# A change to a kernel

A Trainium2 kernel in raw Bass. Each change is traced through the code before it is run; then its result is given, and at the end why.

## The inputs

From the reference program:

~~~python
kernel_name = 'mk_xattn_ffn_d1_seqx_r8_c1ec95'
~~~

The reference program's inputs, by name, type and shape:

~~~text
x: float32 [32, 64, 256]
ctx_1024: float32 [32, 64, 128]
fside_BxSx2_0: float32 [32, 64, 2]
L0_xattn_Wq: float32 [256, 256]
L0_xattn_Wkv: float32 [128, 512]
L0_xattn_Wout: float32 [256, 256]
L0_xattn_bout: float32 [256]
L0_ffn_gate_weight: float32 [64, 256]
L0_ffn_gate_up_proj: float32 [64, 192, 256]
L0_ffn_down_proj: float32 [64, 256, 96]
~~~

## The kernel

This version passes the check below. Parts that the changes do not touch are left out, as marked.

~~~python
import math
import numpy as np
import concourse.bass as bass
from concourse import mybir
from contextlib import ExitStack
F32 = mybir.dt.float32
BF16 = mybir.dt.bfloat16
I32 = mybir.dt.int32
U32 = mybir.dt.uint32
ALU = mybir.AluOpType
ACT = mybir.ActivationFunctionType
AX = mybir.AxisListType
P = 128
BATCH, SEQ, DIM, CTX = 32, 64, 256, 128
HEADS, HD = 32, 8
EXPERTS, INNER, TOPK = 64, 96, 4
TOKENS = BATCH * SEQ
# ... lines 18 to 23 stand in the diff
SCALE = 1.0 / math.sqrt(HD)
TWO_PI = 2.0 * math.pi
ROW = DIM + 4
COL_DEST, COL_W, COL_EXP = DIM, DIM + 1, DIM + 2
HALF = P // 2
# ... lines 29 to 34 left out
C_ID, C_HM, C_IOTA, C_DEST, C_TRI, C_END = 0, 128, 136, 200, 204, 332
class Chain:
    def __init__(self, eng, sem, base=0):
        self.eng, self.sem, self.base, self.n = eng, sem, base, 0
    def after(self, instruction):
        self.n += 1
        instruction.then_inc(self.sem, 1)
    def sync(self):
        self.eng.wait_ge(self.sem, self.base + self.n)
def reached(eng, sem, value):
    if not isinstance(value, int) or value > 0:
        eng.wait_ge(sem, value)
def build(nc, x_d, ctxT_d, pos_d, wq_d, wk_d, wv_d, wo_d, bout_d, gate_d, gu_d, w2_d, const_d, blank_d, out_d):
# ... lines 48 to 51 left out
    with ctx:
        def sb(name, shape, dt=F32):
            return ctx.enter_context(nc.sbuf_tensor(name, shape, dt))
        def sem(name):
            return ctx.enter_context(nc.semaphore(name))
# ... lines 57 to 60 left out
        wo_sb = sb("wo_sb", [P, 2, DIM])
        gate_sb = sb("gate_sb", [P, 2, EXPERTS])
        bout_sb = sb("bout_sb", [P, DIM])
# ... lines 64 to 75 stand in the diff
        trig = sb("trig", [P, 2, TILES, 4])
        nsin = sb("nsin", [P, TILES, 4])
        x_all = sb("x_all", [P, TILES, DIM])
        shared = sb("shared", [P, 14400])
        used = [0, 0]
        def part(phase, *dims):
            n = int(np.prod(dims))
            view = shared[:, used[phase - 1]:used[phase - 1] + n]
            used[phase - 1] += n
# ... lines 85 to 95 stand in the diff
        k_cos = part(1, DIM)
        k_sin = part(1, DIM)
        k_rot = part(1, DIM)
        q_sb = part(1, DIM)
# ... lines 100 to 107 stand in the diff
        probT = part(1, 2, PPG, P)
# ... lines 109 to 154 stand in the diff
        gu_now = part(2, NW, 2, 4 * INNER)
        ids = sb("ids", [1, SUBS], I32)
        xbT = part(2, NW, 2, P)
# ... lines 158 to 165 left out
        bank = [ctx.enter_context(nc.psum_tensor(f"bank{i}", [P, 512], F32)) for i in range(8)]
        ps_q, ps_kv, ps_o, ps_c = bank[0], bank[1], bank[6], bank[7]
        ps_s, ps_t = bank[2:4], bank[4:6]
        o_view = ps_o[:, 0:PAIRS * 2 * (HD + 1)].rearrange("p (h d) -> p h d", d=HD + 1)
        RANK = 256 + EXPERTS
        pp_xT, pp_gu, pp_hT, pp_y = bank[0:2], bank[2:4], bank[4:6], bank[6:8]
        const_in = sem("const_in"); weights_in = sem("weights_in"); later_in = sem("later_in"); pos_in = sem("pos_in")
        first_in = sem("first_in"); second_in = sem("second_in"); rest_in = sem("rest_in")
        ctx_in = [sem(f"ctx_in{p}") for p in range(2)]
        consts_ready = sem("consts_ready"); dve_const = sem("dve_const")
# ... lines 176 to 199 stand in the diff
        passed = sem("passed")
        ids_in = sem("ids_in")
# ... lines 202 to 216 left out
        def alone(eng):
            eng.sem_inc(passed, 1)
# ... lines 219 to 225 left out
        def pipeline(eng, step, total=None, full=0):
# ... lines 227 to 234 left out
            for i in range(5):
                n = run(i, i % 2, i // 2, stages(i), total)
                total = total + n if total is not None else None
            start = total
            with eng.Fori(2, TILES // 2 - 1) as twos:
                base = None if start is None else twos * (2 * full) + (start - 4 * full)
# ... lines 241 to 243 left out
            total = None if start is None else start + full * (TILES - 6)
            for i in range(TILES - 1, TILES + 5):
                n = run(i, i % 2, i // 2, stages(i), total)
                total = total + n if total is not None else None
        block = ctx.enter_context(nc.Block())
        @block.sync
        def _(sp):
            tiles = x_d.rearrange("(t p) d -> p t d", p=P)
            sp.dma_start(x_all[:, 0:1], tiles[:, 0:1]).then_inc(first_in, 16)
# ... lines 253 to 262 left out
            sp.dma_start(blank[:], blank_d).then_inc(later_in, 16)
            sp.dma_start(x_all[:, 2:TILES], tiles[:, 2:TILES]).then_inc(rest_in, 16)
            sp.wait_ge(later_in, 16 * 4)
            view = rows_d.rearrange("(b p) c -> p b c", p=P)
            for k in range(8):
                reached(sp, kv_done, k // 2 + 1)
                sp.dma_start(view[:, k * INIT:(k + 1) * INIT, :],
                             blank[:].unsqueeze(1).to_broadcast([P, INIT, ROW])).then_inc(blank_rows, 16)
# ... lines 271 to 274 left out
            for p in range(2):
                sp.wait_ge(scattered[p], 16 * TOPK * TILES // 2)
            with nc.allow_non_contiguous_dma(reason="one column's number of each half block"):
                sp.dma_start(ids[:], rows_d.rearrange("(n r) c -> r n c", r=HALF)[0:1, :, COL_EXP].bitcast(I32)).then_inc(ids_in, 16)
            loads = rows_d.rearrange("(g j p) c -> g p j c", p=P, j=2)
            def load_rows(rnd, u):
# ... lines 281 to 284 left out
                sp.dma_start(xb[:, u], loads[bass.ds(rnd * NG + u, 1)].rearrange("g p j c -> (g p) j c")).then_inc(xb_in[u], 16)
            def load_down(rnd, u):
                duo = rnd * NG + u
                experts = duo_experts(mybir.EngineType.SP, duo)
                for j in range(2):
                    n, b = (2 * u + j) % NB, duo * 2 + j
                    reached(sp, y_done, (b - NB + 1) * 2)
                    for h in range(2):
                        sp.dma_start(w2_sb[:, n, h, :],
                                     w2_d[bass.ds(experts[2 * j + h], 1)].rearrange("e i d -> (e i) d")).then_inc(w2_in[n], 16)
# ... lines 295 to 312 left out
            for j in range(0, TILES, 2):
                sp.dma_start(res[:, j], res_tok[j * P:(j + 1) * P]).then_inc(res_in[j], 16)
# ... lines 315 to 332 stand in the diff
                s, c, o = (x[:].rearrange("p (h c two) -> p h c two", c=4, two=2) for x in (src, cos_part, sin_part))
                g.tensor_tensor(c, s, cos, ALU.mult)
                g.tensor_tensor(o[:, :, :, 0], s[:, :, :, 1], sin_e, ALU.mult)
                g.tensor_tensor(o[:, :, :, 1], s[:, :, :, 0], sin_o, ALU.mult).then_inc(parts_ready, 1)
                pool.wait_ge(parts_ready, i + 1)
                g.tensor_tensor(out[:], cos_part[:], sin_part[:], ALU.add).then_inc(ready, 1)
            def dispatch(q, ks):
                for k in ks:
                    g.indirect_dma_start(rows_d, bass.IndirectOffsetOnAxis(ap=slot_i[:, q, k:k + 1], axis=0),
                                         rows[:, q, k, :], None).then_inc(scattered[q], 16)
            def step(i, p, half, on):
                if "E" in on:
                    pool.wait_ge(rowvals_ready, i - 4)
                    alone(pool)
                    pool.wait_ge(slot_ready, i - 4)
# ... lines 348 to 359 stand in the diff
                    rotate(i, k_sb, k_cos, k_sin, k_rot, kparts_ready, k_ready)
                    pool.wait_ge(q_in, i + 1)
                    reached(pool, qT_done, i)
# ... lines 363 to 389 stand in the diff
                    pool.wait_ge(yb_ready, rnd * (2 * NG) + (u + 1))
                    alone(pool)
                    g.indirect_dma_start(
                        res_d, bass.IndirectOffsetOnAxis(ap=xb[:, u // 2, u % 2, COL_DEST:COL_DEST + 1].bitcast(I32), axis=0),
                        yb[:, u % NB, :], None, bounds_check=TOKENS * TOPK - 1, oob_is_err=False).then_inc(y_scattered[u % NB], 16)
        @block.scalar
        def _(act):
# ... lines 397 to 417 stand in the diff
                q = 1 - p
                if "L" in on:
                    reached(act, kv_done, i)
                    act.dma_start(ctxT[:, q, :], ctxT_d[:, bass.ds((i + 1) * P, P)]).then_inc(ctx_in[q], 16)
                if "V" in on:
                    exp_group(i - 2, 3)
                if "R" in on:
                    if not isinstance(i, int) or i >= 6:
                        act.wait_ge(scattered[p], 16 * TOPK * (half + -2))
                    act.wait_ge(xh2_ready, i - 3)
                    for k in range(2):
                        a.copy(rows[:, p, k, 0:DIM], xh2[:, p, :])
                if "A" in on:
                    act.wait_ge(kv_done, i + 1)
                    reached(act, kparts_ready, i)
                    a.copy(k_sb[:], ps_kv[:, 0:256]).then_inc(k_in, 1)
                if "R" in on:
                    for k in range(2, TOPK):
# ... lines 436 to 453 stand in the diff
                    act.wait_ge(x2T_done, i - 2)
                    reached(act, router_done, i - 3)
# ... lines 456 to 462 stand in the diff
                                   ps_kv[r, 256:512].rearrange("p (b n d) -> p b n d", b=2, d=HD))
                    m.then_inc(v_ready, 1)
                if "B" in on:
                    exp_group(i - 1, 1)
# ... lines 467 to 505 stand in the diff
                b = duo * 2 + j
                act.wait_ge(hT_done, b + 1)
                reached(act, y_done, (b - 1) * 2)
                a.copy(hidT[:, j, :], pp_hT[j][0:INNER, 0:P]).then_inc(hidT_ready, 1)
            def fetch_weights(duo, u, j, experts):
                b = duo * 2 + j
                reached(act, gu_done, (b - NW + 1) * 2)
                a.copy(gu_now[:, (2 * u + j) % NW, 1, :],
                       gu_sb[:, bass.ds(experts[2 * j + 1], 1)].rearrange("p e c n -> p (e c n)")).then_inc(gu1_ready, 1)
# ... lines 515 to 519 left out
            def result(duo, u, rnd, j):
# ... lines 521 to 523 left out
                a.copy(yb[:, n, :], pp_y[j][:, 0:DIM]).then_inc(yb_ready, 1)
# ... lines 525 to 551 left out
        def _(dve):
# ... lines 553 to 563 stand in the diff
                prep.sync()
            dve.wait_ge(pos_in, 16)
            for axis in range(2):
# ... lines 567 to 574 stand in the diff
            link(v.tensor_scalar(turns[:], ang[:], 1.0 / TWO_PI, NEAREST, ALU.mult, ALU.add))
            link(v.tensor_scalar(turns[:], turns[:], NEAREST, None, ALU.subtract))
            link(v.scalar_tensor_tensor(ang[:], turns[:], -HI, ang[:], ALU.mult, ALU.add))
# ... lines 578 to 598 stand in the diff
                dve.wait_ge(max_ready, n + 1)
                reached(dve, t_done, n - 1)
                v.tensor_tensor(shifted[:, g % 2, :].rearrange("p (h k) -> p h k", h=HG), scores_of(g),
                                mx[:, g % 2, :].unsqueeze(2).to_broadcast([P, HG, SEQ]),
                                ALU.subtract).then_inc(shifted_ready, 1)
            def x_tile(i):
                return x_all[:, bass.ds(i, 1), :].rearrange("p o d -> p (o d)")
            def step(i, p, half, on, base_n):
                ch = Chain(dve, dve_step, base_n)
                def link(x):
                    ch.after(x)
                    ch.sync()
                B, V, M, R, L = (x in on for x in "BVMRL")
# ... lines 612 to 735 stand in the diff
                    v.tensor_copy(slot_i[:, p, :], slot_k[:]).then_inc(slot_ready, 1)
                return ch.n
# ... lines 738 to 743 left out
            def fetch_weights(duo, u, j, experts):
                b = duo * 2 + j
                reached(dve, gu_done, (b - NW + 1) * 2)
                v.tensor_copy(gu_now[:, (2 * u + j) % NW, 0, :],
                              gu_sb[:, bass.ds(experts[2 * j], 1)].rearrange("p e c n -> p (e c n)")).then_inc(gu0_ready, 1)
            def hidden(duo, u, j):
# ... lines 750 to 752 left out
                v.scalar_tensor_tensor(hid[:, j, :], pp_gu[j][:, INNER:2 * INNER], xb[:, u, j, COL_W:COL_W + 1],
                                       silu[:, j, :], ALU.mult, ALU.mult).then_inc(hid_ready, 1)
# ... lines 755 to 768 left out
            def halves(i):
                dve.wait_ge(res_in[i], 16)
                v.tensor_tensor(res[:, i, 0:2, :], res[:, i, 0:2, :], res[:, i, 2:4, :], ALU.add).then_inc(half_sum, 1)
            def whole(i):
                dve.wait_ge(half_sum, i + 1)
                v.tensor_tensor(res[:, i, 0, :], res[:, i, 0, :], res[:, i, 1, :], ALU.add).then_inc(sum_ready, 1)
            def finish(i):
                dve.wait_ge(sum_ready, i + 1)
                v.tensor_tensor(fin[:, i, :], res[:, i, 0, :], x_all[:, i, :], ALU.add).then_inc(fin_ready, 1)
# ... lines 778 to 785 left out
        def _(pe):
            t = nc.tensor
            def mm(out, lhsT, rhs, start=True, stop=True):
                return t.matmul(out, lhsT, rhs, start=start, stop=stop)
# ... lines 790 to 793 left out
            def project(ps, lhsT, w):
                for c in range(2):
                    m = mm(ps, lhsT[:, c, :], w[:, c, :], start=c == 0, stop=c == 1)
                return m
# ... lines 798 to 807 stand in the diff
                reached(pe, prob_ready, n - 1)
                for j in range(PPG):
                    m = t.transpose(ps_t[g % 2][:, j * P:(j + 1) * P], shifted[:, g % 2, j * P:(j + 1) * P], ident)
                m.then_inc(t_done, 1)
            def values(i, p, g):
                n = i * GROUPS + g
                pe.wait_ge(prob_ready, n + 1)
# ... lines 815 to 831 stand in the diff
                if "V" in on:
# ... lines 833 to 838 stand in the diff
                    mm(ps_kv[:, 0:256], ctxT[:, p, :], wk_sb[:])
                    for h in range(2):
                        for b in range(2):
                            m = mm(ps_kv[h * SEQ:(h + 1) * SEQ, 256 + b * P:256 + (b + 1) * P],
                                   ctxT[:, p, b * SEQ:(b + 1) * SEQ], wv_sb[:, h, :])
# ... lines 844 to 871 stand in the diff
                    pe.wait_ge(k_ready, i + 1)
# ... lines 873 to 879 stand in the diff
                    reached(pe, expl_ready, i - 2)
                    two_transposes(ps_c[:, 0:256], attn).then_inc(aT_done, 1)
                if "A" in on:
                    pe.wait_ge(q_ready, i + 1)
                    alone(pe)
                    two_transposes(ps_q, q_rot).then_inc(qT_done, 1)
                if "B" in on:
# ... lines 887 to 902 stand in the diff
            pe.wait_ge(slot_ready, TILES)
# ... lines 904 to 927 left out
            def down(duo, u, rnd, j):
# ... lines 929 to 932 left out
                for h in range(2):
                    r = slice(h * HALF, (h + 1) * HALF)
                    mm(pp_y[j][r, 0:DIM], hidT[:, j, r], w2_sb[:, n, h, :]).then_inc(y_done, 1)
# ... lines 936 to 950 left out
def duos(eng, beat):
# ... lines 952 to 959 left out
    with eng.Fori(1, DUOS // NG) as rounds:
        for u in range(NG):
# ... lines 962 to 968 stand in the diff
    from concourse.bass_utils import run_bass_kernel_spmd
# ... lines 970 to 974 left out
    const = np.zeros((P, C_END), np.float32)
# ... lines 976 to 1003 left out
~~~

## The check

Each version is built for the chip and then run in the instruction-level simulator with its race detector on. The run must end, and the outputs must be finite and agree with the reference within bounds. A version can fail by a data race, a semaphore race, a deadlock, NaN or inf, wrong values, a read of memory that it has not written, or a refusal by the build. The simulator fills memory that was never written with NaN and refuses most reads of bytes that still belong to an earlier tile.

## Change 1, to the kernel above

~~~diff
--- before.py
+++ after.py
@@ -18,6 +18,8 @@
 TILES = TOKENS // P
 GROUPS = 4
 HG = HEADS // GROUPS
+RG = P // GROUPS
+HR = RG // HD
 PAIRS = HEADS // 2
 PPG = PAIRS // GROUPS
 EPS = 1e-5
@@ -64,12 +66,12 @@
         const = sb("const", [P, C_END])
         blank = sb("blank", [P, ROW])
         ident = const[:, C_ID:C_ID + P]
-        hmask = const[:, C_HM:C_HM + HG]
+        hmask = sb("hmask", [P, HR])
         iota_e = const[:, C_IOTA:C_IOTA + EXPERTS]
         tri = sb("tri", [P, P], BF16)
         ones_bf = sb("ones_bf", [P, P], BF16)
         ones_e = sb("ones_e", [P, EXPERTS])
-        neg_half = sb("neg_half", [P, 1])
+        warm = sb("warm", [P, 1])
         pos_sb = sb("pos_sb", [P, TILES, 2])
         ang = sb("ang", [P, 2, TILES, 4])
         turns = sb("turns", [P, 2, TILES, 4])
@@ -85,11 +87,10 @@
             names = "abcdef"[:len(dims)]
             return view.rearrange(f"p ({' '.join(names)}) -> p {' '.join(names)}", **dict(zip(names, dims)))
         ctxT = sb("ctxT", [P, 2, P])
-        st1 = sb("st1", [P, 6])
-        mv1 = sb("mv1", [P, 2])
-        ve1 = sb("ve1", [P, 1])
-        rstd1 = sb("rstd1", [P, 1])
-        shift1 = sb("shift1", [P, 1])
+        stats = sb("stats", [P, 2, 6])
+        mv = sb("mv", [P, 2, 2])
+        rstd = sb("rstd", [P, 2])
+        shift = sb("shift", [P, 2])
         xhat = part(1, DIM)
         xhT = part(1, 2, P)
         k_sb = part(1, DIM)
@@ -100,8 +101,8 @@
         q_cos = part(1, DIM)
         q_sin = part(1, DIM)
         q_rot = part(1, DIM)
-        q_diag = part(1, 2, GROUPS, P)
-        k_mask = part(1, 2, GROUPS, HG, SEQ)
+        qT = part(1, 2, 2, P)
+        k_mask = part(1, 2, 2, 2, HR, SEQ)
         v_pair = part(1, 2, 2, PAIRS, 2, HD + 1)
         mx = sb("mx", [P, 2, HG])
         shifted = part(1, 2, HG * SEQ)
@@ -109,46 +110,35 @@
         rsum = sb("rsum", [P, HEADS])
         attn = sb("attn", [P, DIM])
         attnT = sb("attnT", [P, 2, P])
-        st2 = sb("st2", [P, 6])
-        mv2 = sb("mv2", [P, 2])
-        ve2 = sb("ve2", [P, 1])
-        rstd2 = sb("rstd2", [P, 1])
-        shift2 = sb("shift2", [P, 1])
         xh2 = sb("xh2", [P, 2, DIM])
         xh2T = sb("xh2T", [P, 2, P])
         nmx = sb("nmx", [P, 1])
         expl = sb("expl", [P, EXPERTS])
         esum = sb("esum", [P, 1])
-        resum = sb("resum", [P, 1])
-        probs = sb("probs", [P, EXPERTS])
         top8 = sb("top8", [P, 8])
         idx8 = sb("idx8", [P, 8], U32)
         idxf = sb("idxf", [P, TOPK])
         wsum = sb("wsum", [P, 1])
         wclip = sb("wclip", [P, 1])
         rwsum = sb("rwsum", [P, 1])
-        chosen = sb("chosen", [P, TOPK, EXPERTS])
-        taken = sb("taken", [P, EXPERTS], BF16)
+        chosen = sb("chosen", [P, TOPK, EXPERTS], BF16)
         rows = sb("rows", [P, 2, TOPK, ROW])
-        count = sb("count", [P, EXPERTS])
-        room = sb("room", [P, EXPERTS])
-        base = sb("base", [P, EXPERTS])
-        base_room = sb("base_room", [P, EXPERTS])
-        rank = sb("rank", [P, EXPERTS])
+        over = sb("over", [P, EXPERTS])
+        total = sb("total", [P, EXPERTS])
+        place = sb("place", [P, EXPERTS])
         opens = sb("opens", [P, EXPERTS])
-        more = sb("more", [P, EXPERTS])
         new_n = sb("new_n", [P, EXPERTS])
         first_new = sb("first_new", [P, EXPERTS + 1])
-        step_b = sb("step_b", [P, EXPERTS])
+        block_end = sb("block_end", [P, EXPERTS])
+        jump = sb("jump", [P, EXPERTS])
         spill = sb("spill", [P, EXPERTS])
-        spill_b = sb("spill_b", [P, EXPERTS])
-        open_b = sb("open_b", [P, EXPERTS])
         slot_e = sb("slot_e", [P, EXPERTS])
         slot_r = sb("slot_r", [P, EXPERTS])
+        end_new = sb("end_new", [P, EXPERTS])
         slot_ke = sb("slot_ke", [P, TOPK, EXPERTS])
         slot_k = sb("slot_k", [P, TOPK])
         slot_i = sb("slot_i", [P, 2, TOPK], I32)
-        dest = sb("dest", [P, TOPK])
+        pick = sb("pick", [P, P])
         xb = part(2, NG, 2, ROW)
         yb = part(2, NB, DIM)
         w2_sb = part(2, NB, 2, DIM)[0:INNER]
@@ -176,24 +166,22 @@
         angles_ready = sem("angles_ready"); trig_ready = sem("trig_ready")
         blank_rows = sem("blank_rows")
         gu_in = sem("gu_in")
-        var1_ready = sem("var1_ready"); rstd1_ready = sem("rstd1_ready"); shift1_ready = sem("shift1_ready"); xhat_ready = sem("xhat_ready")
+        mv_ready = sem("mv_ready"); rstd_ready = sem("rstd_ready"); shift_ready = sem("shift_ready"); xhat_ready = sem("xhat_ready")
         xT_done = sem("xT_done"); xhT_ready = sem("xhT_ready")
         kv_done = sem("kv_done"); q_done = sem("q_done")
         k_in = sem("k_in"); q_in = sem("q_in"); kparts_ready = sem("kparts_ready"); qparts_ready = sem("qparts_ready")
         k_ready = sem("k_ready"); q_ready = sem("q_ready")
         kT_done = sem("kT_done"); qT_done = sem("qT_done")
-        qdiag_ready = sem("qdiag_ready"); kmask_ready = sem("kmask_ready"); v_ready = sem("v_ready")
+        qT_ready = sem("qT_ready"); kmask_ready = sem("kmask_ready"); v_ready = sem("v_ready")
         s_done = sem("s_done"); max_ready = sem("max_ready"); shifted_ready = sem("shifted_ready")
         t_done = sem("t_done"); prob_ready = sem("prob_ready"); av_done = sem("av_done")
         rsum_ready = sem("rsum_ready"); attn_ready = sem("attn_ready")
         aT_done = sem("aT_done"); attnT_ready = sem("attnT_ready"); wo_done = sem("wo_done")
-        bias_added = sem("bias_added"); x2_ready = sem("x2_ready")
-        var2_ready = sem("var2_ready"); rstd2_ready = sem("rstd2_ready"); shift2_ready = sem("shift2_ready"); xh2_ready = sem("xh2_ready")
-        slot_e_ready = sem("slot_e_ready"); step_ready = sem("step_ready"); open_ready = sem("open_ready")
-        base_moved = sem("base_moved"); base_ready = sem("base_ready")
+        x2_ready = sem("x2_ready")
+        xh2_ready = sem("xh2_ready")
         x2T_done = sem("x2T_done"); xh2T_ready = sem("xh2T_ready"); router_done = sem("router_done")
         nmx_ready = sem("nmx_ready"); expl_ready = sem("expl_ready")
-        taken_ready = sem("taken_ready"); rank_done = sem("rank_done"); rank_read = sem("rank_read"); slot_ready = sem("slot_ready")
+        chosen_ready = sem("chosen_ready"); rank_done = sem("rank_done"); rank_read = sem("rank_read"); slot_ready = sem("slot_ready")
         rowvals_ready = sem("rowvals_ready")
         scattered = [sem(f"scattered{p}") for p in range(2)]
         dve_step = sem("dve_step")
@@ -315,18 +303,17 @@
         @block.gpsimd
         def _(pool):
             g = nc.gpsimd
-            g.memset(neg_half[:], -0.5).then_inc(consts_ready, 1)
+            g.memset(warm[:], 0.0).then_inc(consts_ready, 1)
             g.memset(ones_e[:], 1.0).then_inc(consts_ready, 1)
             g.memset(ones_bf[:], 1.0).then_inc(consts_ready, 1)
-            g.memset(q_diag[:], 0.0).then_inc(consts_ready, 1)
             g.memset(v_pair[:], 0.0).then_inc(consts_ready, 1)
-            pool.wait_ge(consts_ready, 5)
+            pool.wait_ge(consts_ready, 4)
             for h in range(2):
                 r = slice(h * SEQ, (h + 1) * SEQ)
                 g.memset(v_pair[r, :, :, :, h, HD:HD + 1].rearrange("p s b n o -> p (s b n) o"), 1.0).then_inc(consts_ready, 1)
-            def rstd(var, out, ready, n, done):
-                pool.wait_ge(ready, n)
-                g.tensor_tensor(out[:], var[:], neg_half[:], ALU.pow).then_inc(done, 1)
+            def deviations(i, both):
+                pool.wait_ge(mv_ready, i + 2)
+                g.tensor_scalar(rstd[:, both], mv[:, both, 1], EPS, -0.5, ALU.add, ALU.pow).then_inc(rstd_ready, 1)
             def rotate(i, src, cos_part, sin_part, out, parts_ready, ready):
                 alone(pool)
                 cos, sin_e, sin_o = factors(i)
@@ -348,12 +335,6 @@
                     alone(pool)
                     if "B" in on:
                         dispatch(1 - p, range(2))
-                if "M" in on:
-                    reached(pool, xh2_ready, i - 3)
-                    rstd(ve2, rstd2, var2_ready, i - 2, rstd2_ready)
-                if "L" in on:
-                    reached(pool, xhat_ready, i + 1)
-                    rstd(ve1, rstd1, var1_ready, i + 2, rstd1_ready)
                 if "A" in on:
                     pool.wait_ge(k_in, i + 1)
                     reached(pool, kT_done, i)
@@ -363,27 +344,10 @@
                     rotate(i, q_sb, q_cos, q_sin, q_rot, qparts_ready, q_ready)
                 if "E" in on:
                     dispatch(1 - p, range(2 if "B" in on else 0, TOPK))
-                if "A" in on:
-                    if isinstance(i, int) and i == 0:
-                        pool.wait_ge(later_in, 16 * 4)
-                    pool.wait_ge(xhat_ready, i + 1)
-                    tile = x_all[:, bass.ds(i, 1), :].rearrange("p o d -> p (o d)")
-                    g.tensor_tensor(tile, tile, bout_sb[:], ALU.add).then_inc(bias_added, 1)
-                if "R" in on:
-                    pool.wait_ge(rank_read, i - 3)
-                    g.tensor_tensor(slot_e[:], rank[:], base[:], ALU.add).then_inc(slot_e_ready, 1)
-                    pool.wait_ge(step_ready, i - 3)
-                    g.tensor_tensor(open_b[:], step_b[:], opens[:], ALU.mult).then_inc(open_ready, 1)
-                    pool.wait_ge(open_ready, i - 3)
-                    pool.wait_ge(slot_e_ready, i - 3)
-                    g.tensor_tensor(base[:], base[:], open_b[:], ALU.add).then_inc(base_moved, 1)
-                    pool.wait_ge(base_moved, i - 3)
-                    g.tensor_tensor(base_room[:], base[:], room[:], ALU.add).then_inc(base_ready, 1)
                 if isinstance(i, int) and i == 4:
                     pool.wait_ge(blank_rows, 16 * 8)
-            pool.wait_ge(consts_ready, 7)
-            rstd(ve1, rstd1, var1_ready, 1, rstd1_ready)
-            pool.wait_ge(dve_const, 7)
+            pool.wait_ge(consts_ready, 6)
+            pool.wait_ge(dve_const, 9)
             pipeline(pool, step)
             with pool.Fori(0, DUOS // NG) as rnd:
                 for u in range(2 * NG):
@@ -397,21 +361,21 @@
             a = nc.scalar
             def kmask_part(i, p, hs):
                 for h in hs:
-                    m = a.activation(k_mask[:, p, :, h, :], ps_kv[:, 0:256].rearrange("p (g k) -> p g k", g=GROUPS),
-                                     ACT.Copy, scale=hmask[:, h:h + 1])
+                    m = a.activation(k_mask[:, p, :, :, h, :].rearrange("p c b k -> p (c b) k"),
+                                     ps_kv[:, 0:256].rearrange("p (g k) -> p g k", g=4), ACT.Copy, scale=hmask[:, h:h + 1])
                 return m
             def exp_group(i, g):
                 n = i * GROUPS + g
                 act.wait_ge(t_done, n + 1)
-                reached(act, av_done, n - 1)
+                reached(act, av_done, 2 * (n - 1))
                 a.activation(probT[:, g % 2].rearrange("p j q -> p (j q)"), ps_t[g % 2][:], ACT.Exp,
                              scale=SCALE).then_inc(prob_ready, 1)
             def turned_x(i):
                 act.wait_ge(xT_done, i + 1)
                 reached(act, q_done, i)
                 a.copy(xhT[:].rearrange("p c t -> p (c t)"), ps_q[:, 0:256]).then_inc(xhT_ready, 1)
-            def normed(out, x, rstd_, shift_):
-                return a.activation(out, x, ACT.Identity, scale=rstd_[:, 0:1], bias=shift_[:, 0:1])
+            def normed(out, x, n):
+                return a.activation(out, x, ACT.Identity, scale=rstd[:, n:n + 1], bias=shift[:, n:n + 1])
             def x_tile(i):
                 return x_all[:, bass.ds(i, 1), :].rearrange("p o d -> p (o d)")
             def step(i, p, half, on):
@@ -436,18 +400,18 @@
                         m = a.copy(rows[:, p, k, 0:DIM], xh2[:, p, :])
                     m.then_inc(rowvals_ready, 1)
                 if "M" in on:
-                    act.wait_ge(shift2_ready, i - 2)
+                    act.wait_ge(shift_ready, i + 2)
                     reached(act, rowvals_ready, i - 4)
                     reached(act, x2T_done, i - 4)
-                    normed(xh2[:, q, :], x_tile(i + -3), rstd2, shift2).then_inc(xh2_ready, 1)
+                    normed(xh2[:, q, :], x_tile(i + -3), 1).then_inc(xh2_ready, 1)
                 if "A" in on:
                     act.wait_ge(q_done, i + 1)
                     reached(act, qparts_ready, i)
                     a.copy(q_sb[:], ps_q[:, 256:512]).then_inc(q_in, 1)
                 if "L" in on:
-                    act.wait_ge(shift1_ready, i + 2)
+                    act.wait_ge(shift_ready, i + 2)
                     reached(act, xT_done, i + 1)
-                    normed(xhat[:], x_tile(i + 1), rstd1, shift1).then_inc(xhat_ready, 1)
+                    normed(xhat[:], x_tile(i + 1), 0).then_inc(xhat_ready, 1)
                 if "B" in on:
                     exp_group(i - 1, 0)
                 if "M" in on:
@@ -456,7 +420,7 @@
                     a.copy(xh2T[:].rearrange("p c t -> p (c t)"), ps_c[:, 0:256]).then_inc(xh2T_ready, 1)
                 if "A" in on:
                     if not isinstance(i, int) or i >= 2:
-                        act.wait_ge(av_done, GROUPS * (i - 1))
+                        act.wait_ge(av_done, 2 * GROUPS * (i - 1))
                     for h in range(2):
                         r = slice(h * SEQ, (h + 1) * SEQ)
                         m = a.copy(v_pair[r, p, :, :, h, 0:HD],
@@ -467,39 +431,34 @@
                 if "A" in on:
                     act.wait_ge(kT_done, i + 1)
                     if not isinstance(i, int) or i >= 2:
-                        act.wait_ge(s_done, GROUPS * (i - 1))
-                    kmask_part(i, p, range(0, 3))
+                        act.wait_ge(s_done, 2 * GROUPS * (i - 1))
+                    kmask_part(i, p, range(0, 2))
                 if "M" in on:
-                    reached(act, taken_ready, i - 3)
+                    reached(act, chosen_ready, i - 3)
                     act.wait_ge(nmx_ready, i - 2)
                     a.activation(expl[:], ps_c[:, 256:256 + EXPERTS], ACT.Exp, bias=nmx[:, 0:1],
                                  accum_out=esum[:, 0:1]).then_inc(expl_ready, 1)
                 if "A" in on:
-                    kmask_part(i, p, range(3, 4))
+                    kmask_part(i, p, range(2, 3))
                 if "V" in on:
                     act.wait_ge(aT_done, i - 1)
                     reached(act, wo_done, i - 2)
                     a.copy(attnT[:].rearrange("p c t -> p (c t)"), ps_c[:, 0:256]).then_inc(attnT_ready, 1)
                 if "A" in on:
-                    kmask_part(i, p, range(4, 5))
+                    kmask_part(i, p, range(3, HR)).then_inc(kmask_ready, 1)
                     act.wait_ge(qT_done, i + 1)
-                    for b in range(2):
-                        r = slice(b * SEQ, (b + 1) * SEQ)
-                        m = a.copy(q_diag[r, p, :, r], ps_q[r, 0:256].rearrange("p (g q) -> p g q", g=GROUPS))
-                    m.then_inc(qdiag_ready, 1)
+                    a.copy(qT[:, p].rearrange("p c t -> p (c t)"), ps_q[:, 0:256]).then_inc(qT_ready, 1)
                 if "B" in on:
                     exp_group(i - 1, 2)
-                if "A" in on:
-                    kmask_part(i, p, range(5, HG)).then_inc(kmask_ready, 1)
                 if "L" in on:
                     turned_x(i + 1)
-            act.wait_ge(shift1_ready, 1)
-            normed(xhat[:], x_tile(0), rstd1, shift1).then_inc(xhat_ready, 1)
+            act.wait_ge(shift_ready, 1)
+            normed(xhat[:], x_tile(0), 0).then_inc(xhat_ready, 1)
             act.wait_ge(angles_ready, 1)
             a.activation(trig[:], ang[:], ACT.Sin).then_inc(trig_ready, 1)
             act.wait_ge(const_in, 16)
-            act.wait_ge(consts_ready, 7)
-            a.activation(expl[:, 0:1], neg_half[:], ACT.Exp).then_inc(passed, 1)
+            act.wait_ge(consts_ready, 6)
+            a.activation(expl[:, 0:1], warm[:], ACT.Exp).then_inc(passed, 1)
             turned_x(0)
             pipeline(act, step)
             def turned_hidden(duo, j):
@@ -553,11 +512,9 @@
             v = nc.vector
             first = Chain(dve, dve_step)
             dve.wait_ge(first_in, 16)
-            first.after(v.bn_stats(st1[:], x_all[:, 0, :]))
+            first.after(v.bn_stats(stats[:, 0], x_all[:, 0, :]))
             first.sync()
-            first.after(v.bn_aggr(mv1[:], st1[:]))
-            first.sync()
-            v.tensor_scalar(ve1[:], mv1[:, 1:2], EPS, None, ALU.add).then_inc(var1_ready, 1)
+            v.bn_aggr(mv[:, 0], stats[:, 0]).then_inc(mv_ready, 1)
             prep = Chain(dve, dve_const)
             def link(instruction):
                 prep.after(instruction)
@@ -567,8 +524,6 @@
                 for f in range(2):
                     m = v.tensor_scalar(ang[:, 0, :, 2 * axis + f], pos_sb[:, :, axis], 10000.0 ** (-f / 2), None, ALU.mult)
             link(m)
-            dve.wait_ge(rstd1_ready, 1)
-            v.scalar_tensor_tensor(shift1[:], mv1[:, 0:1], -1.0, rstd1[:], ALU.mult, ALU.mult).then_inc(shift1_ready, 1)
             link(v.tensor_scalar(ang[:, 1], ang[:, 0], math.pi / 2, None, ALU.add))
             NEAREST = 1.5 * 2.0 ** 23
             HI = 6.28125
@@ -578,21 +533,24 @@
             link(v.scalar_tensor_tensor(ang[:], turns[:], -(TWO_PI - HI), ang[:], ALU.mult, ALU.add))
             v.tensor_scalar(ang[:], ang[:], 3.1415925, -3.1415925, ALU.min, ALU.max).then_inc(angles_ready, 1)
             dve.wait_ge(const_in, 16)
+            v.tensor_tensor(hmask[:], const[:, C_HM:C_HM + HR], const[:, C_HM + HR:C_HM + 2 * HR], ALU.add)
             v.tensor_copy(tri[:], const[:, C_TRI:C_TRI + P])
-            v.tensor_copy(dest[:], const[:, C_DEST:C_DEST + TOPK])
-            v.memset(count[:], 0.0)
-            v.memset(room[:], 0.0)
-            v.memset(base[:], 0.0)
-            v.memset(base_room[:], 0.0)
+            for p in range(2):
+                v.tensor_scalar(rows[:, p, :, COL_DEST].bitcast(I32), const[:, C_DEST:C_DEST + TOPK],
+                                float((p - 2) * P * TOPK), None, ALU.add)
+            link(v.memset(pick[:], 0.0))
+            v.memset(over[:], 0.0)
+            v.memset(block_end[:], 0.0)
             v.memset(first_new[:, 0:1], 0.0)
             v.memset(rows[:, :, :, COL_EXP + 1:ROW], 0.0)
+            link(v.memset(pick[0:1, :], 1.0))
             dve.wait_ge(trig_ready, 1)
             link(v.tensor_scalar(nsin[:], trig[:, 0], -1.0, None, ALU.mult))
-            dve.wait_ge(consts_ready, 7)
+            dve.wait_ge(consts_ready, 6)
             def scores_of(g):
                 return ps_s[g % 2][:].rearrange("p (h k) -> p h k", h=HG)
             def group_max(i, g):
-                dve.wait_ge(s_done, i * GROUPS + g + 1)
+                dve.wait_ge(s_done, 2 * (i * GROUPS + g + 1))
                 v.tensor_reduce(mx[:, g % 2, :], scores_of(g), AX.X, ALU.max).then_inc(max_ready, 1)
             def group_shift(i, g):
                 n = i * GROUPS + g
@@ -612,124 +570,111 @@
                 q = 1 - p
                 if M:
                     dve.wait_ge(wo_done, i - 2)
-                    dve.wait_ge(bias_added, i - 2)
                     v.tensor_tensor(x_tile(i + -3), ps_c[:, 256:512], x_tile(i + -3), ALU.add).then_inc(x2_ready, 1)
                 if L:
                     if isinstance(i, int) and i < 2:
                         dve.wait_ge((second_in, rest_in)[i], 16)
-                    ch.after(v.bn_stats(st1[:], x_tile(i + 1)))
+                    ch.after(v.bn_stats(stats[:, 0], x_tile(i + 1)))
                 if M:
                     dve.wait_ge(x2_ready, i - 2)
                     alone(dve)
-                    ch.after(v.bn_stats(st2[:], x_tile(i + -3)))
+                    ch.after(v.bn_stats(stats[:, 1], x_tile(i + -3)))
+                if B:
+                    group_max(i - 1, 0)
+                both = slice(0 if L else 1, 2 if M else 1)
                 if L or M:
                     ch.sync()
                     alone(dve)
                 if L:
-                    ch.after(v.bn_aggr(mv1[:], st1[:]))
+                    m = v.bn_aggr(mv[:, 0], stats[:, 0])
                 if M:
-                    ch.after(v.bn_aggr(mv2[:], st2[:]))
-                if B:
-                    group_max(i - 1, 0)
-                if M:
-                    ch.sync()
-                    v.tensor_scalar(ve2[:], mv2[:, 1:2], EPS, None, ALU.add).then_inc(var2_ready, 1)
-                if L:
-                    ch.sync()
-                    v.tensor_scalar(ve1[:], mv1[:, 1:2], EPS, None, ALU.add).then_inc(var1_ready, 1)
+                    m = v.bn_aggr(mv[:, 1], stats[:, 1])
+                if L or M:
+                    m.then_inc(mv_ready, 1)
                 if R:
                     dve.wait_ge(expl_ready, i - 3)
-                    ch.after(v.reciprocal(resum[:], esum[:]))
+                    alone(dve)
+                    ch.after(v.max(top8[:], expl[:]))
                 if B:
                     group_shift(i - 1, 0)
+                if L or M:
+                    dve.wait_ge(rstd_ready, i + 2)
+                if L:
+                    reached(dve, xhat_ready, i + 1)
+                if M:
+                    reached(dve, xh2_ready, i - 3)
+                if L or M:
+                    v.scalar_tensor_tensor(shift[:, both], mv[:, both, 0], -1.0, rstd[:, both], ALU.mult, ALU.mult).then_inc(shift_ready, 1)
                 if R:
                     ch.sync()
-                    ch.after(v.tensor_scalar(probs[:], expl[:], resum[:, 0:1], None, ALU.mult))
-                if M:
-                    dve.wait_ge(rstd2_ready, i - 2)
-                    reached(dve, xh2_ready, i - 3)
-                    v.scalar_tensor_tensor(shift2[:], mv2[:, 0:1], -1.0, rstd2[:], ALU.mult, ALU.mult).then_inc(shift2_ready, 1)
-                if R:
-                    ch.sync()
                     alone(dve)
-                if R:
-                    ch.after(v.max(top8[:], probs[:]))
-                if R:
-                    ch.sync()
-                    alone(dve)
-                    ch.after(v.max_index(idx8[:], top8[:], probs[:]))
-                if L:
-                    dve.wait_ge(rstd1_ready, i + 2)
-                    reached(dve, xhat_ready, i + 1)
-                    v.scalar_tensor_tensor(shift1[:], mv1[:, 0:1], -1.0, rstd1[:], ALU.mult, ALU.mult).then_inc(shift1_ready, 1)
+                    ch.after(v.max_index(idx8[:], top8[:], expl[:]))
+                    ch.after(v.tensor_reduce(wsum[:], top8[:, 0:TOPK], AX.X, ALU.add))
                 if B:
                     group_max(i - 1, 1)
                 if R:
                     ch.sync()
                     ch.after(v.tensor_copy(idxf[:], idx8[:, 0:TOPK]))
-                    ch.after(v.tensor_reduce(wsum[:], top8[:, 0:TOPK], AX.X, ALU.add))
+                    ch.after(v.scalar_tensor_tensor(wclip[:], esum[:], 1e-12, wsum[:], ALU.mult, ALU.max))
                 if B:
                     group_shift(i - 1, 1)
                 if R:
                     ch.sync()
-                    ch.after(v.tensor_tensor(chosen[:], iota_e.unsqueeze(1).to_broadcast([P, TOPK, EXPERTS]),
-                                             idxf[:].unsqueeze(2).to_broadcast([P, TOPK, EXPERTS]), ALU.is_equal))
-                    ch.after(v.tensor_scalar(wclip[:], wsum[:], 1e-12, None, ALU.max))
-                if R:
-                    ch.sync()
+                    ch.after(v.reciprocal(rwsum[:], wclip[:]))
                     with nc.allow_low_precision(reason="zeros and ones"):
-                        v.tensor_reduce(taken[:], chosen[:].rearrange("p k e -> p e k"), AX.X, ALU.add).then_inc(taken_ready, 1)
-                    ch.after(v.reciprocal(rwsum[:], wclip[:]))
+                        v.tensor_tensor(chosen[:], iota_e.unsqueeze(1).to_broadcast([P, TOPK, EXPERTS]),
+                                        idxf[:].unsqueeze(2).to_broadcast([P, TOPK, EXPERTS]), ALU.is_equal).then_inc(chosen_ready, 1)
                 if V:
-                    dve.wait_ge(av_done, GROUPS * (i - 1))
+                    dve.wait_ge(av_done, 2 * GROUPS * (i - 1))
                     v.reciprocal(rsum[:], o_view[:, :, HD]).then_inc(rsum_ready, 1)
+                if B:
+                    group_max(i - 1, 2)
                 if V:
                     dve.wait_ge(rsum_ready, i - 1)
                     reached(dve, aT_done, i - 2)
                     v.tensor_tensor(attn[:].rearrange("p (h d) -> p h d", d=HD), o_view[:, :, 0:HD],
                                     rsum[:].unsqueeze(2).to_broadcast([P, HEADS, HD]), ALU.mult).then_inc(attn_ready, 1)
-                if B:
-                    group_max(i - 1, 2)
                 if R:
                     dve.wait_ge(rank_done, i - 3)
-                    v.tensor_tensor(rank[:], ps_c[:, RANK:RANK + EXPERTS], count[:], ALU.add)
-                    v.tensor_tensor(count[:], ps_c[:, RANK + EXPERTS:RANK + 2 * EXPERTS], count[:], ALU.add).then_inc(rank_read, 1)
+                    ch.after(v.tensor_tensor(total[:], ps_c[:, RANK + EXPERTS:RANK + 2 * EXPERTS], over[:], ALU.add))
+                    ch.after(v.tensor_tensor(place[:], ps_c[:, RANK:RANK + EXPERTS], over[:], ALU.add))
                 if M:
                     dve.wait_ge(router_done, i - 2)
                     v.tensor_reduce(nmx[:], ps_c[:, 256:256 + EXPERTS], AX.X, ALU.max, negate=True).then_inc(nmx_ready, 1)
                 if B:
                     group_shift(i - 1, 2)
                 if R:
-                    dve.wait_ge(rank_read, i - 3)
-                    reached(dve, base_ready, i - 4)
-                    ch.after(v.tensor_tensor(opens[:], count[:], room[:], ALU.is_gt))
-                    ch.after(v.scalar_tensor_tensor(more[:], room[:], float(HALF), count[:], ALU.add, ALU.is_lt))
-                    ch.after(v.tensor_tensor(spill[:], rank[:], room[:], ALU.is_ge))
+                    ch.sync()
+                    ch.after(v.tensor_scalar(opens[:], total[:], 0.0, None, ALU.is_gt))
                 if B:
                     group_max(i - 1, 3)
                 if R:
                     ch.sync()
-                    link(v.tensor_tensor(new_n[:], opens[:], more[:], ALU.add))
+                    link(v.scalar_tensor_tensor(new_n[:], total[:], float(HALF), opens[:], ALU.is_gt, ALU.add))
                     ch.after(v.tensor_tensor_scan(first_new[:, 1:EXPERTS + 1], ones_e[:], new_n[:], first_new[:, 0:1], ALU.mult, ALU.add))
-                    dve.wait_ge(rowvals_ready, i - 3)
-                    v.tensor_scalar(rows[:, p, :, COL_W], top8[:, 0:TOPK], rwsum[:, 0:1], None, ALU.mult)
+                    ch.after(v.scalar_tensor_tensor(over[:], new_n[:], float(-HALF), total[:], ALU.mult, ALU.add))
                 if B:
                     group_shift(i - 1, 3)
                 if R:
                     ch.sync()
-                    ch.after(v.scalar_tensor_tensor(step_b[:], first_new[:, 0:EXPERTS], float(HALF), base_room[:], ALU.mult, ALU.subtract))
-                    v.scalar_tensor_tensor(room[:], new_n[:], float(HALF), room[:], ALU.mult, ALU.add).then_inc(step_ready, 1)
-                    ch.sync()
-                    v.tensor_copy(first_new[:, 0:1], first_new[:, EXPERTS:EXPERTS + 1])
-                    ch.after(v.tensor_tensor(spill_b[:], spill[:], step_b[:], ALU.mult))
-                    ch.after(v.tensor_copy(rows[:, p, :, COL_DEST].bitcast(I32), dest[:]))
+                    ch.after(v.scalar_tensor_tensor(jump[:], first_new[:, 0:EXPERTS], float(HALF), block_end[:], ALU.mult, ALU.subtract))
+                    ch.after(v.tensor_tensor(slot_e[:], place[:], block_end[:], ALU.add))
+                    dve.wait_ge(rowvals_ready, i - 3)
+                    v.tensor_tensor(rows[:, p, :, COL_W], top8[:, 0:TOPK], rwsum[:, 0:1].to_broadcast([P, TOPK]), ALU.mult)
+                    ch.sync()
+                    ch.after(v.scalar_tensor_tensor(spill[:], place[:], 0.0, jump[:], ALU.is_ge, ALU.mult))
+                    ch.after(v.scalar_tensor_tensor(end_new[:], new_n[:], float(HALF), jump[:], ALU.mult, ALU.add))
+                    ch.after(v.tensor_copy(first_new[:, 0:1], first_new[:, EXPERTS:EXPERTS + 1]))
                     v.tensor_copy(rows[:, p, :, COL_EXP].bitcast(I32), idx8[:, 0:TOPK])
                     ch.sync()
-                    dve.wait_ge(slot_e_ready, i - 3)
-                    ch.after(v.tensor_tensor(slot_r[:], slot_e[:], spill_b[:], ALU.add))
-                    ch.after(v.tensor_scalar(dest[:], dest[:], float(P * TOPK), None, ALU.add))
-                    ch.sync()
-                    link(v.tensor_tensor(slot_ke[:], chosen[:], slot_r[:].unsqueeze(1).to_broadcast([P, TOPK, EXPERTS]), ALU.mult))
+                    ch.after(v.tensor_tensor(slot_r[:], slot_e[:], spill[:], ALU.add))
+                    ch.after(v.tensor_tensor(end_new[:], end_new[:], opens[:], ALU.mult))
+                    v.tensor_scalar(rows[:, p, :, COL_DEST].bitcast(I32), rows[:, p, :, COL_DEST].bitcast(I32),
+                                    float(2 * P * TOPK), None, ALU.add)
+                    ch.sync()
+                    ch.after(v.tensor_tensor(slot_ke[:], chosen[:], slot_r[:].unsqueeze(1).to_broadcast([P, TOPK, EXPERTS]), ALU.mult))
+                    ch.after(v.tensor_tensor(block_end[:], block_end[:], end_new[:], ALU.add))
+                    ch.sync()
                     link(v.tensor_reduce(slot_k[:], slot_ke[:], AX.X, ALU.add))
                     if not isinstance(i, int) or i >= 6:
                         dve.wait_ge(scattered[p], 16 * TOPK * (half + -2))
@@ -798,10 +743,17 @@
             def scores(i, p, g):
                 n = i * GROUPS + g
                 if g == 0:
-                    pe.wait_ge(qdiag_ready, i + 1)
+                    pe.wait_ge(qT_ready, i + 1)
                     pe.wait_ge(kmask_ready, i + 1)
                 reached(pe, shifted_ready, n - 1)
-                mm(ps_s[g % 2][:], q_diag[:, p, g, :], k_mask[:, p, g].rearrange("p h k -> p (h k)")).then_inc(s_done, 1)
+                r = slice(g * RG, (g + 1) * RG)
+                for c in range(2):
+                    for b in range(2):
+                        q = slice(b * SEQ, (b + 1) * SEQ)
+                        m = mm(ps_s[g % 2][q, c * 256:(c + 1) * 256], qT[r, p, c, q],
+                               k_mask[r, p, c, b].rearrange("p h k -> p (h k)"))
+                        if c == 1:
+                            m.then_inc(s_done, 1)
             def turn(i, g):
                 n = i * GROUPS + g
                 pe.wait_ge(shifted_ready, n + 1)
@@ -815,17 +767,17 @@
                 if g == 0:
                     pe.wait_ge(v_ready, i + 1)
                     reached(pe, attn_ready, i)
-                sixteen, b = divmod(g, 2)
                 for j in range(PPG):
-                    for row in range(2):
-                        pair = (2 * sixteen + row) * PPG + j
-                        m = mm(ps_o[b * SEQ:(b + 1) * SEQ, pair * 18:(pair + 1) * 18],
-                               probT[:, g % 2, j, row * SEQ:(row + 1) * SEQ],
+                    pair = (j // 2) * (PAIRS // 2) + g * 2 + j % 2
+                    for b in range(2):
+                        q = slice(b * SEQ, (b + 1) * SEQ)
+                        m = mm(ps_o[q, pair * 18:(pair + 1) * 18], probT[:, g % 2, j, q],
                                v_pair[:, p, b, pair].rearrange("p h d -> p (h d)"))
-                m.then_inc(av_done, 1)
+                        if j == PPG - 1:
+                            m.then_inc(av_done, 1)
             def turn_x(i):
                 pe.wait_ge(xhat_ready, i + 1)
-                reached(pe, qdiag_ready, i)
+                reached(pe, qT_ready, i)
                 two_transposes(ps_q[:, 0:256], xhat).then_inc(xT_done, 1)
             def step(i, p, half, on):
                 q = 1 - p
@@ -833,6 +785,7 @@
                     turn(i - 2, 3)
                 if "B" in on:
                     scores(i - 1, q, 0)
+                    scores(i - 1, q, 1)
                 if "A" in on:
                     reached(pe, kmask_ready, i)
                     pe.wait_ge(ctx_in[p], 16 * (half + 1))
@@ -844,28 +797,28 @@
                     m.then_inc(kv_done, 1)
                 if "V" in on:
                     values(i - 2, p, 2)
-                if "B" in on:
-                    scores(i - 1, q, 1)
+                    values(i - 2, p, 3)
                 if "A" in on:
                     pe.wait_ge(xhT_ready, i + 1)
                     project(ps_q[:, 256:512], xhT, wq_sb).then_inc(q_done, 1)
                 if "B" in on:
                     turn(i - 1, 0)
-                if "V" in on:
-                    values(i - 2, p, 3)
                 if "M" in on:
                     pe.wait_ge(xh2_ready, i - 2)
                     two_transposes(ps_c[:, 0:256], xh2[:, q]).then_inc(x2T_done, 1)
                 if "B" in on:
+                    turn(i - 1, 1)
                     scores(i - 1, q, 2)
-                    turn(i - 1, 1)
+                    scores(i - 1, q, 3)
                 if "M" in on:
                     pe.wait_ge(xh2T_ready, i - 2)
                     project(ps_c[:, 256:256 + EXPERTS], xh2T, gate_sb).then_inc(router_done, 1)
                 if "R" in on:
-                    pe.wait_ge(taken_ready, i - 3)
-                    mm(ps_c[:, RANK:RANK + EXPERTS], tri[:], taken[:])
-                    mm(ps_c[:, RANK + EXPERTS:RANK + 2 * EXPERTS], ones_bf[:], taken[:]).then_inc(rank_done, 1)
+                    pe.wait_ge(chosen_ready, i - 3)
+                    for part_of, cols in ((tri, RANK), (ones_bf, RANK + EXPERTS)):
+                        for k in range(TOPK):
+                            m = mm(ps_c[:, cols:cols + EXPERTS], part_of[:], chosen[:, k, :], start=k == 0, stop=k == TOPK - 1)
+                    m.then_inc(rank_done, 1)
                 if "A" in on:
                     pe.wait_ge(v_ready, i + 1)
                     alone(pe)
@@ -873,7 +826,6 @@
                     alone(pe)
                     two_transposes(ps_kv, k_rot).then_inc(kT_done, 1)
                 if "B" in on:
-                    scores(i - 1, q, 3)
                     values(i - 1, q, 0)
                 if "V" in on:
                     pe.wait_ge(attn_ready, i - 1)
@@ -887,16 +839,18 @@
                     turn(i - 1, 2)
                 if "V" in on:
                     pe.wait_ge(attnT_ready, i - 1)
-                    project(ps_c[:, 256:512], attnT, wo_sb).then_inc(wo_done, 1)
+                    for c in range(2):
+                        mm(ps_c[:, 256:512], attnT[:, c, :], wo_sb[:, c, :], start=c == 0, stop=False)
+                    mm(ps_c[:, 256:512], pick[:], bout_sb[:], start=False).then_inc(wo_done, 1)
                 if "B" in on:
                     values(i - 1, q, 1)
                 if "L" in on:
                     turn_x(i + 1)
                 if isinstance(i, int) and i == 1:
                     pe.wait_ge(later_in, 16 * 4)
-                    pe.wait_ge(dve_const, 7)
+                    pe.wait_ge(dve_const, 9)
             pe.wait_ge(const_in, 16)
-            pe.wait_ge(consts_ready, 7)
+            pe.wait_ge(consts_ready, 6)
             turn_x(0)
             pe.wait_ge(weights_in, 16 * 3)
             pipeline(pe, step)
@@ -962,7 +916,7 @@
             beat(at(rounds, u))
     for u in range(2):
         beat(at(DUOS // NG, u))
-CHAIN_FULL = 25
+CHAIN_FULL = 24
 def kernel(x, ctx_1024, fside_BxSx2_0, L0_xattn_Wq, L0_xattn_Wkv, L0_xattn_Wout, L0_xattn_bout,
            L0_ffn_gate_weight, L0_ffn_gate_up_proj, L0_ffn_down_proj):
     import concourse.bacc as bacc
~~~

### Trace

1. The diff, in order.
   - New constants `RG = 32`, `HR = 4`.
   - `hmask` becomes its own tile `[P, HR]`; `neg_half` becomes `warm`.
   - The two statistics sets `st1/mv1/...` and `st2/mv2/...` merge into `stats`, `mv`, `rstd`, `shift`.
   - `q_diag` becomes `qT [P,2,2,P]`; `k_mask` is `[P,2,2,2,HR,SEQ]`.
   - The router's slot tiles are renamed (`over`, `total`, `place`, `block_end`, `jump`, `end_new`, `pick`); `chosen` is BF16.
   - Semaphores `var1/rstd1/shift1` and `var2/rstd2/shift2` become `mv_ready`, `rstd_ready`, `shift_ready`; `taken_ready` becomes `chosen_ready`; the base and bias semaphores go.
   - GpSimd: constants, `rstd` helper replaced by `deviations`, its calls in `step` and in the prologue removed, bias add and base updates removed.
   - ScalarE: waits on `shift_ready`, `normed` by index, `qT` copy, `av_done` and `s_done` thresholds doubled.
   - VectorE: prologue, `pick`, merged statistics, rewritten router chain.
   - TensorE: four 32-row score matmuls per group, reordered groups, accumulated rank, bias through `pick`.
   - `CHAIN_FULL` 25 to 24.

2. Constant counts. GpSimd increments `consts_ready` for `warm`, `ones_e`, `ones_bf`, `v_pair`: 4, matching `pool.wait_ge(consts_ready, 4)`. The `h` loop adds 2, giving 6, which every later wait names. The removed `q_diag` memset is the missing one. These counts agree.

3. `dve_const`. The printed links are the last `ang[:, 0]` product, `ang[:, 1]`, two on `turns`, two on `ang`, two on `pick`, and `nsin`: 9. The waits for 9 match. The `pick[0:1, :]` write follows the synced zero memset, so its overlap is ordered.

4. Chain length in a full trip. bn_stats twice (2), `max` (3), `max_index` and `wsum` (5), `idxf` and `wclip` (7), `rwsum` (8), `total` and `place` (10), `opens` (11), `new_n` (12), scan and `over` (14), `jump` and `slot_e` (16), `spill`, `end_new`, `first_new` copy (19), `slot_r`, `end_new` (21), `slot_ke`, `block_end` (23), `slot_k` (24). It equals `CHAIN_FULL = 24`. The `first` chain now counts 1 instead of 2; the line handing its total to `pipeline` is left out, so nothing is concluded there.

5. Score matmuls. For g=3, `r = 96:128`, and c, b give outputs `ps_s[1][0:64 or 64:128, 0:256 or 256:512]`. Each is at most 256 fp32 columns of one bank. Row tiles start at 0/32/64/96, which the Trainium skill's TensorE page lists as tile positions. `s_done` gets two increments a group, from the two c=1 matmuls, and `group_max` waits `2 * (n + 1)`. That page also has matmuls completing in program order, so the c=0 writes are covered. `av_done` likewise rises by two a group, and the thresholds `2 * (n - 1)` and `2 * GROUPS * (i - 1)` follow it.

6. Bias by matmul. `pick` has row 0 at one and the rest zero, so `pick.T @ bout_sb` gives row 0 of `bout_sb` on all 128 output rows. The group opens with `start` at c=0, and both later matmuls carry `start=False`. TensorE waits `later_in` 64 and `dve_const` 9 at the end of i=1, before the first "V" trip at i=2. The values are written before they are read.

7. The deviation path: who writes `rstd` and increments `rstd_ready`? The only printed producer is inside
   `def deviations(i, both):` with `pool.wait_ge(mv_ready, i + 2)` and `g.tensor_scalar(rstd[:, both], ...).then_inc(rstd_ready, 1)`.
   A definition emits nothing until it is called. The diff removes the "M" and "L" calls `rstd(ve2, ...)` and `rstd(ve1, ...)` from `step`, and the prologue call `rstd(ve1, rstd1, var1_ready, 1, rstd1_ready)`. In their places stand only the next lines: `if "A" in on:` in `step`, and `pool.wait_ge(dve_const, 9)` then `pipeline(pool, step)` in the prologue. Could an omitted line make the call? Omitted lines are untouched by the diff and belong also to the earlier version, where the name `deviations` is not defined. Thus `rstd_ready` stays 0.

8. The first `shift`. The prologue's `dve.wait_ge(rstd1_ready, 1)` and its `shift1` operation are removed, and no added line replaces them. The only increment of `shift_ready` is in VectorE's `step`, after `dve.wait_ge(rstd_ready, i + 2)`, which for i=0 asks for 2. With `rstd_ready` at 0 this can never pass.

9. Which wait binds first? ScalarE opens with `act.wait_ge(shift_ready, 1)`, value 0. Behind it on the same queue is `a.activation(trig[:], ang[:], ACT.Sin).then_inc(trig_ready, 1)`. VectorE reaches `dve.wait_ge(trig_ready, 1)` in its prologue and stops there, before `nsin`, so `dve_const` stops at 8 and it never enters step 0. GpSimd then stops at `pool.wait_ge(dve_const, 9)`. TensorE stops in `turn_x(0)` at `pe.wait_ge(xhat_ready, 1)`, since `xhat` is written by ScalarE's `normed` after the failing wait. The sync engine's later blank-row DMAs need `kv_done`, which TensorE never raises. Every engine ends in a wait that no remaining instruction can satisfy.

10. What runs before the stop? VectorE's `bn_stats` and `bn_aggr` are linked by `first.sync()`; the `ang` chain is linked; `tri`, `hmask` and the `rows` preparations write disjoint bytes. GpSimd's one-column writes into `v_pair` follow a wait for the zero memset. No race or unwritten read appears in this stretch, and no printed operand is one the Trainium skill rules out.

11. Weighing. The counts, the score tiling and the bias group hold on the printed lines. The missing call and the missing first `shift` leave `shift_ready` at 0 on every schedule, and the circle ScalarE to VectorE to GpSimd closes in the prologue. The run is expected to stop in a deadlock before the first tile is normalised.

Verdict before the run: it deadlocks (chance of passing: 3 in 100).

### Result

The version deadlocked.

~~~text
DeadlockException: Deadlock detected!
simulate(): machine quiescent with 13 timeline(s) still parked — deadlock:
  Core 0: ACT waits for DVE, DVE waits for ACT.
  The program has branches, so an instruction said to be still to come may never run.
  Core 0: ACT is stuck at I-1276 (Activation, kernel.py:378): shift_ready (Sem117) is 0 and must be >= 1. DVE I-2869 (TensorScalarPtr, kernel.py:607) would add 1, but comes 6 instructions after I-2859, where DVE is stuck; 10 more instructions would add to it.
  Core 0: DVE is stuck at I-2859 (TensorScalarPtr, kernel.py:548): trig_ready (Sem112) is 0 and must be >= 1. ACT I-1278 (Activation, kernel.py:458) would add 1, but comes 2 instructions after I-1276, where ACT is stuck.
  Core 0: PL is stuck at I-851 (EventSemaphore, just before kernel.py:321): dve_const (Sem110) is 8 and must be >= 9. DVE I-2859 (TensorScalarPtr, ker
~~~

## Trying a fix

Step 7 found the uncalled `deviations`, step 8 the missing first `shift`, and step 9 the waits reported: `shift_ready` 0 of 1, `trig_ready` 0 of 1, `dve_const` 8 of 9. The repair needs both prologue parts and the call in each L or M trip.

~~~diff
--- before.py
+++ after.py
@@ -336,4 +336,10 @@
                     if "B" in on:
                         dispatch(1 - p, range(2))
+                if "L" in on:
+                    reached(pool, xhat_ready, i + 1)
+                if "M" in on:
+                    reached(pool, xh2_ready, i - 3)
+                if "L" in on or "M" in on:
+                    deviations(i, slice(0 if "L" in on else 1, 2 if "M" in on else 1))
                 if "A" in on:
                     pool.wait_ge(k_in, i + 1)
@@ -348,4 +354,5 @@
                     pool.wait_ge(blank_rows, 16 * 8)
             pool.wait_ge(consts_ready, 6)
+            deviations(-1, slice(0, 1))
             pool.wait_ge(dve_const, 9)
             pipeline(pool, step)
@@ -525,4 +532,6 @@
                     m = v.tensor_scalar(ang[:, 0, :, 2 * axis + f], pos_sb[:, :, axis], 10000.0 ** (-f / 2), None, ALU.mult)
             link(m)
+            dve.wait_ge(rstd_ready, 1)
+            v.scalar_tensor_tensor(shift[:, 0:1], mv[:, 0:1, 0], -1.0, rstd[:, 0:1], ALU.mult, ALU.mult).then_inc(shift_ready, 1)
             link(v.tensor_scalar(ang[:, 1], ang[:, 0], math.pi / 2, None, ALU.add))
             NEAREST = 1.5 * 2.0 ** 23
~~~

The prologue raises `rstd_ready` and `shift_ready` to 1, and trip i raises each to i + 2, as the waits ask. The `xhat_ready` and `xh2_ready` waits guard `rstd` against ScalarE's earlier reads. The call precedes `k_in`, so `q_in`, which follows `normed`, closes no circle. `CHAIN_FULL` is unchanged. The left-out VectorE `pipeline` line and the rewritten router have not yet run and may hide another fault; the printed counts favour a pass. Chance of passing: 77 in 100.

The patched version was refused by the build.

~~~text
AssertionError: tensor_scalar on nc.gpsimd: op0=add and op1=pow must each be one of bypass, add, subtract, mult, max, min, is_equal, is_gt, is_ge, is_le, is_lt, the Pool engine's TENSOR_SCALAR op set (neuron-cc: NCC_IXCG966 "Instruction engine check failed (Pool)"; a bit-vector op pair is a Vector-engine-only form there, NCC_IBIR766). not_equal and the bit-vector ops run on nc.vector.tensor_scalar; divide, pow, mod and abs_max on neither engine's tensor_scalar
  line 964, in kernel: build(nc, *aps, out)
  line 303, in build: @block.gpsimd
  line 356, in _: deviations(-1, slice(0, 1))
  line 316, in deviations: g.tensor_scalar(rstd[:, both], mv[:, both, 1], EPS, -0.5, ALU.add, ALU.pow).then_inc(rstd_ready, 1)
~~~

### A second try, on top of the first

The first fault was a real cause, but its patch fell short: it made `deviations` emit code for the first time, and the build refuses its body. The message names `op0=add and op1=pow` in `g.tensor_scalar`, reached through `deviations(-1, slice(0, 1))`; `pow` is outside the listed set, and on VectorE `tensor_scalar` has it on neither engine either. The simulator has not run this version. Change 1 set this off when it fused the `EPS` addition with the power that the kernel computed before by `g.tensor_tensor(..., neg_half[:], ALU.pow)`. A repair can split the two: `tensor_scalar` adds `EPS`, a semaphore orders the result, and `tensor_tensor` raises it to -0.5. GpSimd keeps the work, so VectorE's chain count stays 24. The constant can be `warm`, whose value does not matter to the warming `Exp`; it needs two columns for `both`.

~~~diff
--- before.py
+++ after.py
@@ -72,5 +72,5 @@
         ones_bf = sb("ones_bf", [P, P], BF16)
         ones_e = sb("ones_e", [P, EXPERTS])
-        warm = sb("warm", [P, 1])
+        warm = sb("warm", [P, 2])
         pos_sb = sb("pos_sb", [P, TILES, 2])
         ang = sb("ang", [P, 2, TILES, 4])
@@ -168,4 +168,5 @@
         gu_in = sem("gu_in")
         mv_ready = sem("mv_ready"); rstd_ready = sem("rstd_ready"); shift_ready = sem("shift_ready"); xhat_ready = sem("xhat_ready")
+        eps_added = sem("eps_added")
         xT_done = sem("xT_done"); xhT_ready = sem("xhT_ready")
         kv_done = sem("kv_done"); q_done = sem("q_done")
@@ -304,5 +305,5 @@
         def _(pool):
             g = nc.gpsimd
-            g.memset(warm[:], 0.0).then_inc(consts_ready, 1)
+            g.memset(warm[:], -0.5).then_inc(consts_ready, 1)
             g.memset(ones_e[:], 1.0).then_inc(consts_ready, 1)
             g.memset(ones_bf[:], 1.0).then_inc(consts_ready, 1)
@@ -314,5 +315,7 @@
             def deviations(i, both):
                 pool.wait_ge(mv_ready, i + 2)
-                g.tensor_scalar(rstd[:, both], mv[:, both, 1], EPS, -0.5, ALU.add, ALU.pow).then_inc(rstd_ready, 1)
+                g.tensor_scalar(rstd[:, both], mv[:, both, 1], EPS, None, ALU.add).then_inc(eps_added, 1)
+                pool.wait_ge(eps_added, i + 2)
+                g.tensor_tensor(rstd[:, both], rstd[:, both], warm[:, both], ALU.pow).then_inc(rstd_ready, 1)
             def rotate(i, src, cos_part, sin_part, out, parts_ready, ready):
                 alone(pool)
@@ -466,5 +469,5 @@
             act.wait_ge(const_in, 16)
             act.wait_ge(consts_ready, 6)
-            a.activation(expl[:, 0:1], warm[:], ACT.Exp).then_inc(passed, 1)
+            a.activation(expl[:, 0:1], warm[:, 0:1], ACT.Exp).then_inc(passed, 1)
             turned_x(0)
             pipeline(act, step)
~~~

The power returns to the `tensor_tensor` form that the passing kernel used, and the sum uses `add`, which the message permits. `eps_added` becomes 1 in the prologue and i + 2 in trip i. VectorE and ScalarE read `rstd` only behind `rstd_ready`, so the intermediate sum stays unseen. `consts_ready` still ends at 6. The first version built whole, so a second refusal is unlikely; the remaining risk is a race or a wrong count in the rewritten router, which has never run. Chance of passing: 80 in 100.

The patched version passed the check.

The pass confirms that the calls, the first `shift` and the split power end the deadlock and the refusal; nothing was run on a chip. The patch cures the fault, giving up the fused GpSimd instruction for two with a wait on `eps_added`; the paired statistics stay. No run tested the first `shift` or a guarding wait alone. Both tries count `i + 2` in trip i, which needs an "L" or an "M" in every trip up to the last one that uses `rstd`; the lines that set the stages are left out, and the pass agrees with that count.

## Why change 1 failed

The rule that decides the deadlock, from the code, is that an increment must be issued on a path that its waiter does not block. Before the change VectorE's prologue wrote `shift1` and raised its semaphore ahead of the wait for `trig_ready`, which kept ScalarE's opening wait free. A chip would hang too: the Trainium skill's page on debugging hangs names unsatisfiable semaphore waits as a cause.

The second fault has another rule, from the build's message: an instruction's operations must be in its engine's set for that kind of instruction. The earlier kernel kept to it by adding `EPS` on VectorE and taking the power with `tensor_tensor` on GpSimd. The uncalled helper hid the breach, since its body emitted nothing to check.

The trace in hindsight. The forecast of the deadlock was right, and steps 7 to 9 decided it.

Step 11 is false in "the circle ScalarE to VectorE to GpSimd": the circle has two members, ScalarE and VectorE, and GpSimd only waits on VectorE. Step 1 is false where it lists `pick` among the renamed slot tiles of the router: `pick` is a new tile for the bias matmul, as step 6 uses it.

The trace found that `deviations` is never called, but did not ask whether its `add` and `pow` would be accepted once it is; the first try brought that refusal out.

The recounted numbers hold: `consts_ready` 6, `dve_const` 9, chain 24. Step 4 left open how the `first` total reaches `pipeline`; step 6's "first "V" trip at i=2" rests on left-out stage lines. The first run stopped before the lines of steps 5 and 6 mattered. The patched version leaves them as they are and passed, which agrees with both steps.

To carry over. When a change merges helpers and renames their semaphores, check that each new helper is called, that its body uses only operations its engine takes in that kind of instruction, and that every wait on a new semaphore, in the prologue or in the loop, has an increment that does not sit behind the waiting engine's own later signal.
